# A change to a kernel

A Trainium2 kernel in raw Bass. Each change is traced through the code before it is run; then its result is given, and at the end why.

## The inputs

The reference program's inputs, by name, type and shape:

~~~text
x: float32 [4, 1024, 512]
ctx_1024: float32 [4, 1024, 512]
L0_xattn_Wq: float32 [512, 512]
L0_xattn_Wk: float32 [512, 512]
L0_xattn_Wv: float32 [512, 512]
L0_xattn_bv: float32 [512]
L0_xattn_Wo: float32 [512, 512]
L0_xattn_bo: float32 [512]
L0_ffn_controller: float32 [512, 32, 4]
L0_ffn_f1: float32 [512, 32, 4, 32]
L0_ffn_bias: float32 [32, 4, 32]
L0_ffn_f2: float32 [32, 4, 32, 512]
~~~

## The kernel

This version passes the check below. Parts that the changes do not touch are left out, as marked.

~~~python
from contextlib import ExitStack
import concourse.bass as bass
from concourse import mybir
F32 = mybir.dt.float32
F32R = mybir.dt.float32r
BF16 = mybir.dt.bfloat16
ALU = mybir.AluOpType
ACT = mybir.ActivationFunctionType
AX = mybir.AxisListType
P = 128
B, S, D = 4, 1024, 512
H, HD = 16, 32
HG = 4
NG = H // HG
T = B * S
CH = 512
NCH = T // CH
KD = D // P
TT = CH // P
E, ES = 32, 4
NE = E * ES
F = 32
GT = E
NGR = T // GT
E4 = NE // 4
EPS = 1e-5
# ... lines 27 to 30 left out
def scratch(nc):
    m = Plan()
    m.q_hi = nc.dram_tensor("q_hi", (NG, P, T), F32).ap()
    m.q_lo = nc.dram_tensor("q_lo", (NG, P, T), F32).ap()
    m.k_hi = nc.dram_tensor("k_hi", (NG, P, T), F32).ap()
    m.k_lo = nc.dram_tensor("k_lo", (NG, P, T), F32).ap()
    m.v = nc.dram_tensor("v_rows", (T, D), F32).ap()
# ... lines 38 to 43 stand in the diff
def project(nc, a, m):
    with ExitStack() as ctx:
        def sb(name, shape, dt):
            return ctx.enter_context(nc.sbuf_tensor(name, shape, dt))
        def sem(name):
            return ctx.enter_context(nc.semaphore(name))
        w_raw = sb("w_raw", [P, 3, KD, D], F32)
        w_hi = sb("w_hi", [P, 3, KD, D], F32R)
        w_lo = sb("w_lo", [P, 3, KD, D], F32R)
        bv_row = sb("bv_row", [P, D], F32)
        ident = sb("ident", [P, P], F32)
        x_in = sb("x_in", [P, TT, D], F32)
        xn = sb("xn", [P, TT, D], F32)
# ... lines 57 to 66 left out
        stats = sb("stats", [P, TT, 6], F32)
        mv = sb("mv", [P, TT, 2], F32)
        ve = sb("ve", [P, TT], F32)
        sd = sb("sd", [P, TT], F32)
        r0 = sb("r0", [P, TT], F32)
        r1 = sb("r1", [P, TT], F32)
        r2 = sb("r2", [P, TT], F32)
        rstd = sb("rstd", [P, TT], F32)
        gate = sb("gate", [P, 1], F32)
        bank = ctx.enter_context(nc.psum_tensor("p1_bank", [P, 8, 512], F32))
# ... lines 77 to 81 left out
        x_loaded = sem("x_loaded")
# ... lines 83 to 85 left out
        chain = sem("chain")
# ... lines 87 to 89 left out
        hi_done = sem("hi_done")
        lo_done = sem("lo_done")
# ... lines 92 to 101 left out
        CHAIN = 8
# ... lines 103 to 178 left out
                def link(c, n, ins):
                    ins.then_inc(chain, 1)
                    dve.wait_ge(chain, c * CHAIN + n)
# ... lines 182 to 295 left out
def attend(nc, a, m):
    NIT = B * NG
    ST = S // P
    SLOTS = 3
# ... lines 300 to 302 left out
    STEPS = [(0, 0), (0, 3), (0, 1), (0, 2)] + [(1, j) for j in (4, 0, 5, 1, 6, 2, 7, 3)]
    NS = len(STEPS)
# ... lines 305 to 307 left out
    EARLY = len(CHUNKS)
# ... lines 309 to 317 left out
    INVERT = {2: 1, 7: 0}
    DIVIDE = {4: 1, 8: 0}
# ... lines 320 to 348 left out
    RINGS = {}
    with ExitStack() as ctx:
        def sb(name, shape, dt):
            return ctx.enter_context(nc.sbuf_tensor(name, shape, dt))
        def sem(name):
            return ctx.enter_context(nc.semaphore(name))
        ks = [sb(f"k_stack{i}", [P, HG, S], F32R) for i in range(SLOTS)]
# ... lines 356 to 361 left out
        ident = sb("ident2", [P, P], F32)
# ... lines 363 to 374 left out
        bank = ctx.enter_context(nc.psum_tensor("p2_bank", [P, 8, 512], F32))
        SR, MR = 3, 3
        SB, MX, OB, DB = 0, 3, 6, 7
        const_in = sem("const_in")
# ... lines 379 to 432 left out
        def load(eng, it):
            done = loaded[it % SLOTS]
            load_q(eng, it, 0, done)
            load_k(eng, it, slice(0, S), done)
            load_q(eng, it, 1, done)
            load_v(eng, it)
        with nc.Block() as block:
# ... lines 440 to 559 left out
                def take(it, half):
                    act.wait_ge(step_done, it * NS + (4 if half == 0 else NS))
                    if it > 0:
                        act.wait_ge(divided, it * 2 + half - 1)
                    act.copy(o_sb[:, half], bank[:, OB]).then_inc(o_read, 1)
                    act.copy(d_sb[:, half], bank[:, DB]).then_inc(o_read, 1)
# ... lines 566 to 586 left out
            def _(pe):
# ... lines 588 to 641 left out
                def sums(k):
                    c0, w = SPAN[k][0] - CH * STEPS[k][0], SPAN[k][1]
                    for h in range(HG):
                        mm = pe.matmul(bank[h * HD:(h + 1) * HD, DB, c0:c0 + w], ones[:],
                                       pt[:, k % 2, h, 0:w], start=(k in (0, 4)), stop=(k in (3, NS - 1)),
                                       tile_position=(0, h * HD), skip_group_check=True)
                    mm.then_inc(step_done, 1)
# ... lines 649 to 666 left out
                pe.wait_ge(row_ready, SLOTS)
                for h in range(HG):
                    score(0, 0, h)
                for it in range(NIT):
                    for k in range(NS):
# ... lines 672 to 706 stand in the diff
        ve = sb("ve3", [P, 1], F32)
        sd = sb("sd3", [P, 1], F32)
        r0 = sb("r03", [P, 1], F32)
        r1 = sb("r13", [P, 1], F32)
        rstd = sb("rstd3", [P, 1], F32)
# ... lines 712 to 728 stand in the diff
        attended = sem("attended")
        x2_done = sem("x2_done")
# ... lines 731 to 738 stand in the diff
        tie_done = sem("tie_done")
# ... lines 740 to 1039 stand in the diff
    NJG = E4 // JG
    NK = DC * NJG
    NT = T // P
    UT = 4
    NU = NT // UT
    GQ = P // GT
    RAW = 3
    RING = 3
    YR = 3
    XR = 4
    TB = 6
    with ExitStack() as ctx:
        def sb(name, shape, dt):
            return ctx.enter_context(nc.sbuf_tensor(name, shape, dt))
        def sem(name):
            return ctx.enter_context(nc.semaphore(name))
        in_hi = sb("in_hi", [P, E4, NGR], F32R)
        in_lo = sb("in_lo", [P, E4, NGR], F32R)
        raw = sb("f2_raw", [P, RAW, 4, JG, P], F32)
# ... lines 1059 to 1062 left out
        pick = sb("pick_in", [P, NT, P], F32)
        x2 = sb("x2_in", [P, XR, UT, P], F32)
        ident = sb("ident4", [P, P], F32)
        bank = ctx.enter_context(nc.psum_tensor("p4_bank", [P, 8, 512], F32))
        ident_in = sem("ident4_in")
        raw_in = [sem(f"f2_in{i}") for i in range(RAW)]
# ... lines 1069 to 1071 left out
        in_hi_done = sem("in_hi_done")
        in_lo_done = sem("in_lo_done")
# ... lines 1074 to 1078 left out
        turned = sem("y_turned")
        rows_a = sem("y_rows_a")
        rows_v = sem("y_rows_v")
        summed = sem("summed")
# ... lines 1083 to 1087 left out
        with nc.Block() as block:
            @block.sync
            def _(sp):
# ... lines 1091 to 1120 left out
                for i in range(XR):
                    sp.wait_ge(stored[i], 16 * (DC * NU // XR))
            @block.gpsimd
            def _(pool):
                for k in range(NK):
                    pool.wait_ge(w_hi_done, k + 1)
                    if k >= RING:
                        pool.wait_ge(made, k - RING + 1)
                    pool.tensor_tensor(w_lo[:, k % RING], raw[:, k // 4 % RAW, k % 4], w_hi[:, k % RING].bitcast(F32),
                                       ALU.subtract).then_inc(w_lo_done, 1)
# ... lines 1131 to 1137 stand in the diff
                        act.wait_ge(made, k - RING + 1)
                    act.copy(w_hi[:, k % RING], raw[:, k // 4 % RAW, k % 4]).then_inc(w_hi_done, 1)
                def keep(k):
                    act.wait_ge(made, k + 1)
                    for q in (0, 2):
                        es = q * E4 + k % NJG * JG
                        act.copy(y_t[:, :, es:es + JG],
                                 bank[:, k % 2 * 4 + q].rearrange("p (e g) -> p g e", e=JG)).then_inc(kept_a, 1)
                def rows(v):
                    for n in (0, 2):
                        t = v * UT + n
                        act.wait_ge(turned, t + 1)
                        if n == 0 and v >= YR:
                            act.wait_ge(summed, v - YR + 1)
                        act.copy(y[:, v % YR, n * GQ:(n + 1) * GQ].rearrange("p g d -> p (g d)"),
                                 bank[:, t % NT % TB]).then_inc(rows_a, 1)
# ... lines 1154 to 1156 left out
                for c in range(DC):
# ... lines 1158 to 1163 left out
                            weight_hi(k + RING)
                    for u in range(NU):
                        rows(c * NU + u)
            @block.vector
# ... lines 1168 to 1176 stand in the diff
                        es = q * E4 + k % NJG * JG
                        dve.tensor_copy(y_t[:, :, es:es + JG],
                                        bank[:, k % 2 * 4 + q].rearrange("p (e g) -> p g e", e=JG)).then_inc(kept_v, 1)
                def rows(v):
                    for n in (1, 3):
                        t = v * UT + n
                        dve.wait_ge(turned, t + 1)
                        if n == 1 and v >= YR:
                            dve.wait_ge(summed, v - YR + 1)
                        dve.tensor_copy(y[:, v % YR, n * GQ:(n + 1) * GQ].rearrange("p g d -> p (g d)"),
                                        bank[:, t % NT % TB]).then_inc(rows_v, 1)
                def add(v):
                    dve.wait_ge(x_in[v % XR], 16 * (v // XR + 1))
                    dve.wait_ge(summed, v + 1)
                    out = x2[:, v % XR].rearrange("p n d -> p (n d)")
                    dve.tensor_tensor(out, bank[:, TB + v % 2], out, ALU.add).then_inc(added, 1)
# ... lines 1193 to 1206 left out
            def _(pe):
# ... lines 1208 to 1238 left out
                def combine(c, u):
# ... lines 1240 to 1246 left out
                    for n in range(UT):
                        for g in range(GQ):
                            mm = pe.matmul(bank[g * GT:(g + 1) * GT, TB + u % 2, n * P:(n + 1) * P],
                                           pick[:, u * UT + n, g * GT:(g + 1) * GT], y[:, v % YR, n * GQ + g],
                                           start=True, stop=True, tile_position=(0, g * GT))
                    mm.then_inc(summed, 1)
                for c in range(DC):
# ... lines 1254 to 1258 left out
                    pe.wait_ge(kept_v, (c + 1) * NJG * 2)
                    turn(c, 0)
                    turn(c, 1)
                    for u in range(NU):
# ... lines 1263 to 1277 stand in the diff
        return np.ascontiguousarray(np.asarray(x))
    i = inputs
    ctx = arr(i["ctx_1024"])
    r = np.arange(P)
    ban = np.where(r[:, None] >= r[None, :], np.float32(MASKED), np.float32(0))
    ban0 = ban.copy()
    ban0[0, 0] = 0.0
    out = {
# ... lines 1286 to 1289 left out
        "wv_t": arr(arr(i["L0_xattn_Wv"]).T),
        "wo_t": arr(arr(i["L0_xattn_Wo"]).T),
        "bv": arr(i["L0_xattn_bv"]),
        "bo": arr(i["L0_xattn_bo"]),
        "controller": arr(i["L0_ffn_controller"]).reshape(D, NE),
        "f1": arr(i["L0_ffn_f1"]).reshape(D, NE * F),
        "bias_col": arr(arr(i["L0_ffn_bias"]).reshape(4, E4, F).transpose(0, 2, 1)).reshape(P, E4),
        "f2": arr(arr(i["L0_ffn_f2"]).reshape(4, E4, F, KD, P).transpose(0, 2, 3, 1, 4)).reshape(P, KD, E4, P),
# ... lines 1298 to 1304 stand in the diff
    import numpy as np
    import concourse.bacc as bacc
    from concourse.bass_utils import run_bass_kernel_spmd
    nc = bacc.Bacc("TRN2", target_bir_lowering=False, num_devices=1)
    arrays, a = {}, Plan()
    for name, x in layout(**inputs).items():
        arrays["in_" + name] = x
        a.__dict__[name] = nc.dram_tensor("in_" + name, x.shape, mybir.dt.from_np(x.dtype), kind="ExternalInput").ap()
# ... lines 1313 to 1316 left out
~~~

## The check

Each version is built for the chip and then run in the instruction-level simulator with its race detector on. The run must end, and the outputs must be finite and agree with the reference within bounds. A version can fail by a data race, a semaphore race, a deadlock, NaN or inf, wrong values, a read of memory that it has not written, or a refusal by the build. The simulator fills memory that was never written with NaN and refuses most reads of bytes that still belong to an earlier tile. The race detector takes semaphore waits and drains, with what follows from them, as order. Queue order serves between TensorE's matmuls and transposes, except in the row-tile case below; on another engine it does not order a compute instruction's write after an earlier compute instruction's read, whatever the distance. It also counts as data races, when nothing orders them, two engines on one PSUM bank and 32-partition quadrant, reads included; two matmuls from different row tiles of one tiling mode into one bank and quadrant; and two Pool instructions in which different Q7 cores both read or both write the same 16 partitions, the cores being counted from each operand's start partition. A wait on an engine's compute instruction covers its earlier compute instructions. Most reads of SBUF or PSUM bytes last written under another tensor's name are refused, padding included.

## Change 1, to the kernel above

~~~diff
--- before.py
+++ after.py
@@ -38,6 +38,7 @@
     m.o = nc.dram_tensor("o_t", (NG, P, T), F32).ap()
     m.pick = nc.dram_tensor("pick_rows", (T // P, NE, P), F32).ap()
     m.x2 = nc.dram_tensor("x_mid", (T, D), F32).ap()
+    m.xn = nc.dram_tensor("x_mid_norm", (T, D), F32).ap()
     return m
 def held(eng, value):
     return value if isinstance(value, int) else eng.snap(value)
@@ -672,35 +673,30 @@
                         full_width(it, k)
                         values(it, k)
                         sums(k)
-def dispatch(nc, a, m, inner):
-    NT = S // P
-    GB = S // GT
+def route(nc, a, m, pick_tok):
+    NT = T // P
     GQ = P // GT
     CHAIN = 7
+    XR = 3
+    MID, END = 2, 3
     with ExitStack() as ctx:
         def sb(name, shape, dt):
             return ctx.enter_context(nc.sbuf_tensor(name, shape, dt))
         def sem(name):
             return ctx.enter_context(nc.semaphore(name))
-        f1 = sb("f1_sb", [P, KD, NE * F], F32)
-        disp = sb("disp_t", [P, KD, NE, GB], F32)
-        wo_raw = disp[:, 0, 0:NE // 2].rearrange("p e g -> p (e g)").rearrange("p (k n) -> p k n", k=KD)
+        wo_raw = sb("wo_raw", [P, KD, D], F32)
         wo_hi = sb("wo_hi", [P, KD, D], F32R)
         wo_lo = sb("wo_lo", [P, KD, D], F32R)
         ctl = sb("ctl", [P, KD, NE], F32)
         bo_row = sb("bo_row", [P, D], F32)
-        bias = sb("bias_sb", [P, E4], F32)
         ident = sb("ident3", [P, P], F32)
         tie = sb("tie", [P, GT], F32)
-        blocks = sb("blocks3", [P, GQ], F32)
-        o_raw = sb("o_raw", [P, 2, KD, P], F32)
-        o_hi = sb("o_hi", [P, 2, KD, P], F32R)
-        o_lo = sb("o_lo", [P, 2, KD, P], F32R)
-        xb = sb("xb", [P, 2, D], F32)
-        x2 = sb("x2", [P, 2, D], F32)
-        xn = sb("xn3", [P, D], F32)
-        xn_hi = sb("xn_hi", [P, 2, D], F32R)
-        xn_lo = sb("xn_lo", [P, 2, D], F32R)
+        o_raw = sb("o_raw", [P, XR, KD, P], F32)
+        o_hi = sb("o_hi", [P, XR, KD, P], F32R)
+        o_lo = sb("o_lo", [P, XR, KD, P], F32R)
+        xb = sb("xb", [P, XR, D], F32)
+        x2 = sb("x2", [P, XR, D], F32)
+        xn = sb("xn3", [P, XR, D], F32)
         xn_t = sb("xn_t", [P, 2, KD, P], F32)
         stats = sb("stats3", [P, 6], F32)
         mv = sb("mv3", [P, 2], F32)
@@ -712,17 +708,16 @@
         gate = sb("gate3", [P, 1], F32)
         logits = sb("logits", [P, P], F32)
         best = sb("best", [P, GQ], F32)
-        pick_t = sb("pick_t", [P, 2, P], F32)
-        pick = sb("pick", [P, 2, GQ, NE], F32R)
+        pick_t = sb("pick_t", [P, XR, P], F32)
         bank = ctx.enter_context(nc.psum_tensor("p3_bank", [P, 8, 512], F32))
-        A, TB, LB, DB, EB, FB = 0, 2, 3, 4, 5, (7, 4)
+        A, TB, LB, DB = 0, 2, 4, 6
         const_in = sem("c3_in")
-        f1_in = sem("f1_in")
         wo_split = sem("wo_split")
-        o_loaded = [sem(f"o_loaded{i}") for i in range(2)]
-        x_loaded = [sem(f"x3_loaded{i}") for i in range(2)]
-        x2_stored = [sem(f"x2_stored{i}") for i in range(2)]
-        pick_stored = [sem(f"pick_stored{i}") for i in range(2)]
+        o_loaded = [sem(f"o_loaded{i}") for i in range(XR)]
+        x_loaded = [sem(f"x3_loaded{i}") for i in range(XR)]
+        x2_stored = [sem(f"x2_stored{i}") for i in range(XR)]
+        xn_stored = [sem(f"xn_stored{i}") for i in range(XR)]
+        pick_stored = [sem(f"pick_stored{i}") for i in range(XR)]
         o_hi_done = sem("o_hi_done")
         o_lo_done = sem("o_lo_done")
         xb_done = sem("xb_done")
@@ -731,8 +726,6 @@
         chain = sem("chain3")
         sd_done = sem("sd3_done")
         xn_done = sem("xn3_done")
-        xn_hi_done = sem("xn3_hi_done")
-        xn_lo_done = sem("xn3_lo_done")
         turned = sem("turned")
         xn_t_done = sem("xn_t_done")
         routed = sem("routed")
@@ -740,300 +733,303 @@
         best_done = sem("best_done")
         pick_t_done = sem("pick_t_done")
         pick_turned = sem("pick_turned")
-        pick_done = sem("pick_done")
+        pick_kept = sem("pick_kept")
+        o_src = m.o.rearrange("g p (i s) -> i p g s", s=P)
+        x_src = a.x.rearrange("b s d -> (b s) d").rearrange("(i p) d -> i p d", p=P)
+        x2_dst = m.x2.rearrange("(i p) d -> i p d", p=P)
+        xn_dst = m.xn.rearrange("(i p) d -> i p d", p=P)
+        with nc.Block() as block:
+            @block.sync
+            def _(sp):
+                sp.dma_start(wo_raw[:], a.wo_t.rearrange("(k p) n -> p k n", p=P)).then_inc(const_in, 16)
+                def load(i):
+                    if i >= XR:
+                        sp.wait_ge(o_lo_done, i - XR + 1)
+                    sp.dma_start(o_raw[:, i % XR], o_src[i]).then_inc(o_loaded[i % XR], 16)
+                    if i >= XR:
+                        sp.wait_ge(x2_done, i - XR + 1)
+                    sp.dma_start(xb[:, i % XR], x_src[i]).then_inc(x_loaded[i % XR], 16)
+                load(0)
+                for dst, src in ((bo_row[:], a.bo.unsqueeze(0).broadcast_to([P, D])),
+                                 (ident[:], a.ident), (ctl[:], a.controller.rearrange("(k p) n -> p k n", p=P)),
+                                 (tie[:], a.tie_row.unsqueeze(0).broadcast_to([P, GT]))):
+                    sp.dma_start(dst, src).then_inc(const_in, 16)
+                for i in range(1, NT):
+                    load(i)
+            @block.gpsimd
+            def _(pool):
+                pool.wait_ge(const_in, 16 * 5)
+                for i in range(NT):
+                    pool.wait_ge(o_hi_done, i + 1)
+                    if i >= XR:
+                        pool.wait_ge(attended, i - XR + 1)
+                    pool.tensor_tensor(o_lo[:, i % XR], o_raw[:, i % XR], o_hi[:, i % XR].bitcast(F32),
+                                       ALU.subtract).then_inc(o_lo_done, 1)
+                    pool.wait_ge(x_loaded[i % XR], (i // XR) * 16 + 16)
+                    pool.tensor_tensor(xb[:, i % XR], xb[:, i % XR], bo_row[:], ALU.add).then_inc(xb_done, 1)
+            @block.scalar
+            def _(act):
+                act.wait_ge(const_in, 16 * 5)
+                act.copy(wo_hi[:], wo_raw[:]).then_inc(wo_split, 1)
+                def o_part(i):
+                    act.wait_ge(o_loaded[i % XR], (i // XR) * 16 + 16)
+                    if i >= XR:
+                        act.wait_ge(attended, i - XR + 1)
+                    act.copy(o_hi[:, i % XR], o_raw[:, i % XR]).then_inc(o_hi_done, 1)
+                o_part(0)
+                o_part(1)
+                for s in range(NT + END):
+                    mid, end = s - MID, s - END
+                    if s + 2 < NT:
+                        o_part(s + 2)
+                    if 0 <= mid < NT:
+                        act.wait_ge(turned, mid + 1)
+                        if mid >= 2:
+                            act.wait_ge(routed, mid - 1)
+                        act.copy(xn_t[:, mid % 2], bank[:, TB + mid % 2]).then_inc(xn_t_done, 1)
+                    if s < NT:
+                        act.wait_ge(chain, s * CHAIN + 3)
+                        act.activation(sd[:], ve[:], ACT.Sqrt).then_inc(sd_done, 1)
+                        act.dma_start(x2_dst[s], x2[:, s % XR]).then_inc(x2_stored[s % XR], 16)
+                    if 0 <= end:
+                        act.wait_ge(pick_turned, end + 1)
+                        act.copy(pick_tok[:, end], bank[:, DB + end % 2, 0:NE]).then_inc(pick_kept, 1)
+                        act.dma_start(m.pick[end], pick_t[:, end % XR]).then_inc(pick_stored[end % XR], 16)
+                    if s < NT:
+                        act.wait_ge(xn_done, s + 1)
+                        act.dma_start(xn_dst[s], xn[:, s % XR]).then_inc(xn_stored[s % XR], 16)
+                for u in range(XR):
+                    n = len(range(u, NT, XR))
+                    act.wait_ge(x2_stored[u], 16 * n)
+                    act.wait_ge(xn_stored[u], 16 * n)
+                    act.wait_ge(pick_stored[u], 16 * n)
+            @block.vector
+            def _(dve):
+                dve.wait_ge(const_in, 16 * 5)
+                dve.wait_ge(wo_split, 1)
+                dve.tensor_tensor(wo_lo[:], wo_raw[:], wo_hi[:].bitcast(F32), ALU.subtract).then_inc(wo_split, 1)
+                def link(i, n, ins):
+                    ins.then_inc(chain, 1)
+                    dve.wait_ge(chain, i * CHAIN + n)
+                grouped = "p (g t) -> p g t"
+                def choose(i):
+                    dve.wait_ge(routed, i + 1)
+                    if i > 0:
+                        dve.wait_ge(pick_t_done, i)
+                    dve.tensor_tensor(logits[:].rearrange(grouped, g=GQ),
+                                      bank[:, LB + i % 2, 0:P].rearrange(grouped, g=GQ),
+                                      tie[:].unsqueeze(1).broadcast_to([P, GQ, GT]),
+                                      ALU.add).then_inc(tie_done, 1)
+                    dve.wait_ge(tie_done, i + 1)
+                    dve.tensor_reduce(best[:], logits[:].rearrange(grouped, g=GQ), AX.X,
+                                      ALU.max).then_inc(best_done, 1)
+                    if i >= XR:
+                        dve.wait_ge(pick_stored[i % XR], (i // XR) * 16)
+                        dve.wait_ge(pick_turned, i - XR + 1)
+                    dve.wait_ge(best_done, i + 1)
+                    dve.tensor_tensor(pick_t[:, i % XR].rearrange(grouped, g=GQ),
+                                      logits[:].rearrange(grouped, g=GQ),
+                                      best[:].unsqueeze(2).broadcast_to([P, GQ, GT]),
+                                      ALU.is_equal).then_inc(pick_t_done, 1)
+                def normalize(i):
+                    dve.wait_ge(attended, i + 1)
+                    dve.wait_ge(xb_done, i + 1)
+                    if i >= XR:
+                        dve.wait_ge(x2_stored[i % XR], (i // XR) * 16)
+                    dve.tensor_tensor(x2[:, i % XR], bank[:, A + i % 2], xb[:, i % XR],
+                                      ALU.add).then_inc(x2_done, 1)
+                    dve.wait_ge(x2_done, i + 1)
+                    link(i, 1, dve.bn_stats(stats[:], x2[:, i % XR]))
+                    dve.memset(gate[:], 0.0)
+                    link(i, 2, dve.bn_aggr(mv[:], stats[:]))
+                    dve.tensor_scalar(ve[:], mv[:, 1:2], EPS, None, ALU.add).then_inc(chain, 1)
+                def apply(i):
+                    dve.wait_ge(sd_done, i + 1)
+                    link(i, 4, dve.reciprocal(r0[:], sd[:]))
+                    link(i, 5, dve.scalar_tensor_tensor(r1[:], r0[:], r0[:, 0:1], ve[:], ALU.mult, ALU.mult))
+                    link(i, 6, dve.tensor_scalar(r1[:], r1[:], -0.5, 1.5, ALU.mult, ALU.add))
+                    link(i, 7, dve.tensor_tensor(rstd[:], r0[:], r1[:], ALU.mult))
+                    if i >= XR:
+                        dve.wait_ge(xn_stored[i % XR], (i // XR) * 16)
+                        dve.wait_ge(turned, i - XR + 1)
+                    dve.tensor_scalar(xn[:, i % XR], x2[:, i % XR], mv[:, 0:1], rstd[:], ALU.subtract,
+                                      ALU.mult).then_inc(xn_done, 1)
+                for s in range(NT + MID):
+                    if s < NT:
+                        normalize(s)
+                    if s >= MID:
+                        choose(s - MID)
+                    if s < NT:
+                        apply(s)
+            @block.tensor
+            def _(pe):
+                pe.wait_ge(wo_split, 2)
+                def project_out(i, ks):
+                    for k in ks:
+                        oh, ol = o_hi[:, i % XR, k], o_lo[:, i % XR, k]
+                        pe.matmul(bank[:, A + i % 2], oh, wo_hi[:, k], start=(k == 0), stop=False)
+                        pe.matmul(bank[:, A + i % 2], oh, wo_lo[:, k], start=False, stop=False)
+                        mm = pe.matmul(bank[:, A + i % 2], ol, wo_hi[:, k], start=False, stop=(k == KD - 1))
+                    return mm
+                for s in range(NT + END):
+                    mid, end = s - MID, s - END
+                    if s < NT:
+                        pe.wait_ge(o_lo_done, s + 1)
+                        if s >= 2:
+                            pe.wait_ge(x2_done, s - 1)
+                        project_out(s, range(0, KD // 2))
+                    if 0 <= mid < NT:
+                        pe.wait_ge(xn_done, mid + 1)
+                        if mid >= 2:
+                            pe.wait_ge(xn_t_done, mid - 1)
+                        for k in range(KD):
+                            mm = pe.transpose(bank[:, TB + mid % 2, k * P:(k + 1) * P], xn[:, mid % XR, k * P:(k + 1) * P],
+                                              ident[:])
+                        mm.then_inc(turned, 1)
+                    if s < NT:
+                        project_out(s, range(KD // 2, KD)).then_inc(attended, 1)
+                    if 0 <= end:
+                        pe.wait_ge(pick_t_done, end + 1)
+                        if end >= 2:
+                            pe.wait_ge(pick_kept, end - 1)
+                        pe.transpose(bank[:, DB + end % 2, 0:P], pick_t[:, end % XR], ident[:]).then_inc(pick_turned, 1)
+                    if 0 <= mid < NT:
+                        pe.wait_ge(xn_t_done, mid + 1)
+                        if mid >= 2:
+                            pe.wait_ge(tie_done, mid - 1)
+                        for k in range(KD):
+                            mm = pe.matmul(bank[:, LB + mid % 2, 0:P], ctl[:, k], xn_t[:, mid % 2, k],
+                                           start=(k == 0), stop=(k == KD - 1))
+                        mm.then_inc(routed, 1)
+def dispatch(nc, a, m, pick_tok, inner):
+    NT = T // P
+    GQ = P // GT
+    TS = 4
+    SETS = NT // TS
+    EQ = 4
+    NQ = E4 // EQ
+    with ExitStack() as ctx:
+        def sb(name, shape, dt):
+            return ctx.enter_context(nc.sbuf_tensor(name, shape, dt))
+        def sem(name):
+            return ctx.enter_context(nc.semaphore(name))
+        raw = sb("xn_raw", [P, 2, NT, P], F32)
+        x_hi = sb("xn_hi", [P, NT, P], F32R)
+        x_lo = sb("xn_lo", [P, NT, P], F32R)
+        f1 = sb("f1_sb", [P, 2, NE, F], F32)
+        disp = sb("disp_t", [P, NE, NGR], F32)
+        bias = sb("bias_sb", [P, E4], F32)
+        bank = ctx.enter_context(nc.psum_tensor("p3b_bank", [P, 8, 512], F32))
+        bias_in = sem("bias_in")
+        raw_in = [sem(f"xn_raw_in{i}") for i in range(2)]
+        f1_in = [sem(f"f1_in{i}") for i in range(2)]
+        hi_done = sem("xd_hi_done")
+        lo_done = sem("xd_lo_done")
         gathered = sem("gathered")
         taken_a = sem("taken_a")
         taken_v = sem("taken_v")
         hidden = sem("hidden")
-        biased = sem("biased")
-        relued = sem("relued")
-        o_src = m.o.rearrange("g p (i s) -> i p g s", s=P)
-        x_src = a.x.rearrange("b s d -> (b s) d").rearrange("(i p) d -> i p d", p=P)
-        x2_dst = m.x2.rearrange("(i p) d -> i p d", p=P)
+        summed = sem("inner_summed")
+        xn_src = m.xn.rearrange("(i p) (k d) -> k p i d", p=P, d=P)
+        f1_src = a.f1.rearrange("(k p) (e f) -> k p e f", p=P, f=F)
         with nc.Block() as block:
             @block.sync
             def _(sp):
-                for dst, src in ((wo_raw, a.wo_t.rearrange("(k p) n -> p k n", p=P)),
-                                 (ident[:], a.ident), (ctl[:], a.controller.rearrange("(k p) n -> p k n", p=P)),
-                                 (bo_row[:], a.bo.unsqueeze(0).broadcast_to([P, D])),
-                                 (tie[:], a.tie_row.unsqueeze(0).broadcast_to([P, GT])),
-                                 (blocks[:], a.block_cols), (bias[:], a.bias_col)):
-                    sp.dma_start(dst, src).then_inc(const_in, 16)
-                def load(i, n, first):
-                    tile, free = held(sp, i), held(sp, i - 1)
-                    if not (first and n < 2):
-                        sp.wait_ge(o_lo_done, free)
-                    sp.dma_start(o_raw[:, n % 2], o_src[tile]).then_inc(o_loaded[n % 2], 16)
-                    if not (first and n < 2):
-                        sp.wait_ge(x2_done, free)
-                    sp.dma_start(xb[:, n % 2], x_src[tile]).then_inc(x_loaded[n % 2], 16)
-                load(0, 0, True)
-                load(1, 1, True)
-                sp.dma_start(f1[:], a.f1.rearrange("(k p) n -> p k n", p=P)).then_inc(f1_in, 16)
-                for n in range(2, NT):
-                    load(n, n, True)
-                with sp.Fori(1, B) as b:
-                    for n in range(NT):
-                        load(b * NT + n, n, False)
-            def stages(b, n):
-                known = isinstance(b, int)
-                return (not (known and b == B), not (known and b == 0 and n < 1) and not (known and b == B and n > 0),
-                        not (known and b == 0 and n < 2))
+                def load(k):
+                    if k >= 2:
+                        sp.wait_ge(lo_done, (k - 1) * SETS)
+                    for h in range(2):
+                        sp.dma_start(raw[:, k % 2, h * NT // 2:(h + 1) * NT // 2], xn_src[k, :, h * NT // 2:(h + 1) * NT // 2]
+                                     ).then_inc(raw_in[k % 2], 16)
+                    if k >= 2:
+                        sp.wait_ge(hidden, (k - 1) * NQ)
+                    sp.dma_start(f1[:, k % 2], f1_src[k]).then_inc(f1_in[k % 2], 16)
+                load(0)
+                sp.dma_start(bias[:], a.bias_col).then_inc(bias_in, 16)
+                for k in range(1, KD):
+                    load(k)
             @block.gpsimd
             def _(pool):
-                pool.wait_ge(const_in, 16 * 7)
-                def o_part(b, n):
-                    pool.wait_ge(o_hi_done, b * NT + n + 1)
-                    pool.tensor_tensor(o_lo[:, n % 2], o_raw[:, n % 2], o_hi[:, n % 2].bitcast(F32),
-                                       ALU.subtract).then_inc(o_lo_done, 1)
-                def x_part(b, n):
-                    pool.wait_ge(x_loaded[n % 2], (b * (NT // 2) + n // 2) * 16 + 16)
-                    pool.tensor_tensor(xb[:, n % 2], xb[:, n % 2], bo_row[:], ALU.add).then_inc(xb_done, 1)
-                def body(b, first, last):
-                    for n in range(NT):
-                        i = b * NT + n
-                        if n < NT - 1 or not last:
-                            o_part(b + (n + 1) // NT, (n + 1) % NT)
-                            x_part(b + (n + 1) // NT, (n + 1) % NT)
-                        pool.wait_ge(xn_hi_done, i + 1)
-                        if not (first and n < 2):
-                            pool.wait_ge(gathered, (i - 1) * KD)
-                        pool.tensor_tensor(xn_lo[:, n % 2], xn[:], xn_hi[:, n % 2].bitcast(F32),
-                                           ALU.subtract).then_inc(xn_lo_done, 1)
-                o_part(0, 0)
-                x_part(0, 0)
-                body(0, True, False)
-                with pool.Fori(1, B - 1) as b:
-                    body(b, False, False)
-                body(B - 1, False, True)
+                for k in range(KD):
+                    for n in range(SETS):
+                        part = slice(n * TS, (n + 1) * TS)
+                        pool.wait_ge(hi_done, k * SETS + n + 1)
+                        if k > 0:
+                            pool.wait_ge(gathered, (k - 1) * SETS + n + 1)
+                        pool.tensor_tensor(x_lo[:, part], raw[:, k % 2, part], x_hi[:, part].bitcast(F32),
+                                           ALU.subtract).then_inc(lo_done, 1)
+            def rows(n):
+                return (disp[:, :, n * TS * GQ:(n + 1) * TS * GQ].rearrange("p e (t g) -> p e t g", g=GQ),
+                        bank[:, n % 2 * GQ:(n % 2 + 1) * GQ].rearrange("p g (t e) -> p e t g", t=TS))
             @block.scalar
             def _(act):
-                act.wait_ge(const_in, 16 * 7)
-                act.copy(wo_hi[:], wo_raw).then_inc(wo_split, 1)
-                def o_part(b, n, first):
-                    act.wait_ge(o_loaded[n % 2], (b * (NT // 2) + n // 2) * 16 + 16)
-                    if not (first and n < 2):
-                        act.wait_ge(attended, b * NT + n - 1)
-                    act.copy(o_hi[:, n % 2], o_raw[:, n % 2]).then_inc(o_hi_done, 1)
-                def take(b, n, k):
-                    act.wait_ge(gathered, (b * NT + n - 2) * KD + k + 1)
-                    if n == 2 and k == 0 and not (isinstance(b, int) and b == 0):
-                        act.wait_ge(hidden, b * 2)
-                    to = (n - 2) % NT
-                    act.copy(disp[:, k, :, to * GQ:(to + 1) * GQ].rearrange("p e g -> p g e"),
-                             bank[:, EB + k % 2].rearrange("p (g e) -> p g e", g=GQ)).then_inc(taken_a, 1)
-                def slot(b, n, first, last):
-                    i = b * NT + n
-                    head, middle, tail = stages(b, n)
-                    if head and not (last and n == NT - 1):
-                        o_part(b + (n + 1) // NT, (n + 1) % NT, first and n < 1)
-                    if middle:
-                        act.wait_ge(turned, i)
-                        if not (first and n < 3):
-                            act.wait_ge(routed, i - 2)
-                        act.copy(xn_t[:, (n - 1) % 2], bank[:, TB]).then_inc(xn_t_done, 1)
-                    if tail:
-                        take(b, n, 0)
-                    if head:
-                        act.wait_ge(chain, i * CHAIN + 3)
-                        act.activation(sd[:], ve[:], ACT.Sqrt).then_inc(sd_done, 1)
-                    if tail:
-                        take(b, n, 2)
-                        take(b, n, 3)
-                        act.dma_start(m.pick[i - 2], pick_t[:, n % 2]).then_inc(pick_stored[n % 2], 16)
-                    if head:
-                        act.dma_start(x2_dst[i], x2[:, n % 2]).then_inc(x2_stored[n % 2], 16)
-                        act.wait_ge(xn_done, i + 1)
-                        if not (first and n < 2):
-                            act.wait_ge(gathered, (i - 1) * KD)
-                        act.copy(xn_hi[:, n % 2], xn[:]).then_inc(xn_hi_done, 1)
-                o_part(0, 0, True)
-                for n in range(NT):
-                    slot(0, n, True, False)
-                with act.Fori(1, B - 1) as b:
-                    for n in range(NT):
-                        slot(b, n, False, False)
-                for n in range(NT):
-                    slot(B - 1, n, False, True)
-                for n in range(2):
-                    slot(B, n, False, True)
-                for u in range(2):
-                    act.wait_ge(x2_stored[u], 16 * B * NT // 2)
-                    act.wait_ge(pick_stored[u], 16 * B * NT // 2)
+                def high(k, n):
+                    part = slice(n * TS, (n + 1) * TS)
+                    act.wait_ge(raw_in[k % 2], (k // 2) * 32 + 32)
+                    if k > 0:
+                        act.wait_ge(gathered, (k - 1) * SETS + n + 1)
+                        act.wait_ge(lo_done, (k - 1) * SETS + n + 1)
+                    act.copy(x_hi[:, part], raw[:, k % 2, part]).then_inc(hi_done, 1)
+                for n in range(SETS):
+                    high(0, n)
+                for k in range(KD):
+                    for n in range(0, SETS, 2):
+                        act.wait_ge(gathered, k * SETS + n + 1)
+                        if k > 0 and n == 0:
+                            act.wait_ge(hidden, k * NQ)
+                        act.copy(*rows(n)).then_inc(taken_a, 1)
+                        if k + 1 < KD:
+                            for h in range(max(n - 1, 0), n + 1):
+                                high(k + 1, h)
+                    if k + 1 < KD:
+                        high(k + 1, SETS - 1)
             @block.vector
             def _(dve):
-                dve.wait_ge(const_in, 16 * 7)
-                dve.wait_ge(wo_split, 1)
-                dve.tensor_tensor(wo_lo[:], wo_raw, wo_hi[:].bitcast(F32), ALU.subtract).then_inc(wo_split, 1)
-                def link(i, n, ins):
-                    ins.then_inc(chain, 1)
-                    dve.wait_ge(chain, i * CHAIN + n)
-                grouped = "p (g t) -> p g t"
-                def choose(b, i, n, first):
-                    dve.wait_ge(routed, i - 1)
-                    if not (first and n == 2):
-                        dve.wait_ge(pick_t_done, i - 2)
-                    dve.tensor_tensor(logits[:].rearrange(grouped, g=GQ),
-                                      bank[:, LB, 0:P].rearrange(grouped, g=GQ),
-                                      tie[:].unsqueeze(1).broadcast_to([P, GQ, GT]),
-                                      ALU.add).then_inc(tie_done, 1)
-                    dve.wait_ge(tie_done, i - 1)
-                    dve.tensor_reduce(best[:], logits[:].rearrange(grouped, g=GQ), AX.X,
-                                      ALU.max).then_inc(best_done, 1)
-                    if not (first and n < 4):
-                        dve.wait_ge(pick_stored[n % 2], (b * (NT // 2) + (n - 2) // 2) * 16)
-                        dve.wait_ge(pick_turned, i - 3)
-                    dve.wait_ge(best_done, i - 1)
-                    dve.tensor_tensor(pick_t[:, n % 2].rearrange(grouped, g=GQ),
-                                      logits[:].rearrange(grouped, g=GQ),
-                                      best[:].unsqueeze(2).broadcast_to([P, GQ, GT]),
-                                      ALU.is_equal).then_inc(pick_t_done, 1)
-                    dve.wait_ge(pick_turned, i - 1)
-                    if not (first and n < 4):
-                        dve.wait_ge(gathered, (i - 3) * KD)
-                    dve.tensor_tensor(pick[:, n % 2],
-                                      bank[:, DB, 0:NE].unsqueeze(1).broadcast_to([P, GQ, NE]),
-                                      blocks[:].unsqueeze(2).broadcast_to([P, GQ, NE]),
-                                      ALU.mult).then_inc(pick_done, 1)
-                def slot(b, n, first):
-                    i = b * NT + n
-                    head, _, tail = stages(b, n)
-                    if tail:
-                        choose(b, i, n, first)
-                    if head:
-                        dve.wait_ge(attended, i + 1)
-                        dve.wait_ge(xb_done, i + 1)
-                        if not (first and n < 2):
-                            dve.wait_ge(x2_stored[n % 2], (b * (NT // 2) + n // 2) * 16)
-                        dve.tensor_tensor(x2[:, n % 2], bank[:, A + n % 2], xb[:, n % 2],
-                                          ALU.add).then_inc(x2_done, 1)
-                        dve.wait_ge(x2_done, i + 1)
-                        link(i, 1, dve.bn_stats(stats[:], x2[:, n % 2]))
-                        dve.memset(gate[:], 0.0)
-                        link(i, 2, dve.bn_aggr(mv[:], stats[:]))
-                        dve.tensor_scalar(ve[:], mv[:, 1:2], EPS, None, ALU.add).then_inc(chain, 1)
-                    if tail:
-                        dve.wait_ge(gathered, (i - 2) * KD + 2)
-                        to = (n - 2) % NT
-                        dve.tensor_copy(disp[:, 1, :, to * GQ:(to + 1) * GQ].rearrange("p e g -> p g e"),
-                                        bank[:, EB + 1].rearrange("p (g e) -> p g e", g=GQ)).then_inc(taken_v, 1)
-                    if head:
-                        dve.wait_ge(sd_done, i + 1)
-                        link(i, 4, dve.reciprocal(r0[:], sd[:]))
-                        link(i, 5, dve.scalar_tensor_tensor(r1[:], r0[:], r0[:, 0:1], ve[:], ALU.mult, ALU.mult))
-                        link(i, 6, dve.tensor_scalar(r1[:], r1[:], -0.5, 1.5, ALU.mult, ALU.add))
-                        link(i, 7, dve.tensor_tensor(rstd[:], r0[:], r1[:], ALU.mult))
-                        if not (first and n < 1):
-                            dve.wait_ge(xn_lo_done, i)
-                            dve.wait_ge(turned, i)
-                        dve.tensor_scalar(xn[:], x2[:, n % 2], mv[:, 0:1], rstd[:], ALU.subtract,
-                                          ALU.mult).then_inc(xn_done, 1)
-                    if n == 1 and not first:
-                        layer_one(b)
-                def layer_one(b):
-                    for half in range(2):
-                        es = slice(half * (E4 // 2), (half + 1) * (E4 // 2))
-                        dve.wait_ge(hidden, b * 2 + half - 1)
-                        to = inner[:, es, :].rearrange("p e (b g) -> p b e g", b=B)[:, b - 1]
-                        dve.tensor_tensor(to, bank[:, FB[half]].rearrange("p (e g) -> p e g", g=GB),
-                                          bias[:, es].unsqueeze(2).broadcast_to([P, E4 // 2, GB]),
-                                          ALU.add).then_inc(biased, 1)
-                        dve.wait_ge(biased, b * 2 + half - 1)
-                        dve.tensor_scalar(to, to, 0.0, None, ALU.max).then_inc(relued, 1)
-                for n in range(NT):
-                    slot(0, n, True)
-                with dve.Fori(1, B) as b:
-                    for n in range(NT):
-                        slot(b, n, False)
-                for n in range(2):
-                    slot(B, n, False)
+                dve.wait_ge(bias_in, 16)
+                for k in range(KD):
+                    for n in range(1, SETS, 2):
+                        dve.wait_ge(gathered, k * SETS + n + 1)
+                        if k > 0 and n == 1:
+                            dve.wait_ge(hidden, k * NQ)
+                        dve.tensor_copy(*rows(n)).then_inc(taken_v, 1)
+                    for n in range(NQ):
+                        part = inner[:, n * EQ:(n + 1) * EQ]
+                        got = bank[:, n].rearrange("p (e g) -> p e g", e=EQ)
+                        dve.wait_ge(hidden, k * NQ + n + 1)
+                        if k == 0:
+                            dve.tensor_tensor(part, got, bias[:, n * EQ:(n + 1) * EQ].unsqueeze(2).broadcast_to([P, EQ, NGR]),
+                                              ALU.add).then_inc(summed, 1)
+                        else:
+                            dve.wait_ge(summed, (k - 1) * NQ + n + 1)
+                            dve.tensor_tensor(part, got, part, ALU.add).then_inc(summed, 1)
             @block.tensor
             def _(pe):
-                pe.wait_ge(wo_split, 2)
-                def project_out(n, ks):
-                    for k in ks:
-                        oh, ol = o_hi[:, n % 2, k], o_lo[:, n % 2, k]
-                        pe.matmul(bank[:, A + n % 2], oh, wo_hi[:, k], start=(k == 0), stop=False)
-                        pe.matmul(bank[:, A + n % 2], oh, wo_lo[:, k], start=False, stop=False)
-                        mm = pe.matmul(bank[:, A + n % 2], ol, wo_hi[:, k], start=False, stop=(k == KD - 1))
-                    return mm
-                def gather(i, n, first, ks):
-                    for k in ks:
-                        oldest = first and n == 2
-                        if k == 0 and not oldest:
-                            pe.wait_ge(taken_a, (i - 2) * 3 - 1)
-                        if k == 1 and not oldest:
-                            pe.wait_ge(taken_a, (i - 2) * 3)
-                        if k == 2:
-                            pe.wait_ge(taken_a, (i - 2) * 3 + 1)
-                        if k == 3:
-                            pe.wait_ge(taken_v, i - 1)
-                        out = bank[:, EB + k % 2]
-                        rhs = pick[:, n % 2].rearrange("p g e -> p (g e)")
-                        pe.matmul(out, xn_hi[:, n % 2, k * P:(k + 1) * P], rhs, start=True, stop=False)
-                        pe.matmul(out, xn_lo[:, n % 2, k * P:(k + 1) * P], rhs, start=False,
-                                  stop=True).then_inc(gathered, 1)
-                def slot(b, n, first):
-                    i = b * NT + n
-                    head, middle, tail = stages(b, n)
-                    if head:
-                        pe.wait_ge(o_lo_done, i + 1)
-                        if not (first and n < 2):
-                            pe.wait_ge(x2_done, i - 1)
-                        project_out(n, range(0, KD // 2))
-                    if tail:
-                        pe.wait_ge(pick_t_done, i - 1)
-                        if n == 2 and not first:
-                            pe.wait_ge(biased, b * 2)
-                        if not (first and n == 2):
-                            pe.wait_ge(pick_done, i - 2)
-                        pe.transpose(bank[:, DB, 0:P], pick_t[:, n % 2], ident[:]).then_inc(pick_turned, 1)
-                    if head:
-                        project_out(n, range(KD // 2, KD)).then_inc(attended, 1)
-                    if middle:
-                        pe.wait_ge(xn_done, i)
-                        if not (first and n == 1):
-                            pe.wait_ge(xn_t_done, i - 1)
-                        for k in range(KD):
-                            mm = pe.transpose(bank[:, TB, k * P:(k + 1) * P], xn[:, k * P:(k + 1) * P], ident[:])
-                        mm.then_inc(turned, 1)
-                    if tail:
-                        pe.wait_ge(xn_lo_done, i - 1)
-                        pe.wait_ge(pick_done, i - 1)
-                        gather(i, n, first, (0, 1))
-                    if middle:
-                        pe.wait_ge(xn_t_done, i)
-                        if not (first and n == 1):
-                            pe.wait_ge(tie_done, i - 1)
-                        for k in range(KD):
-                            mm = pe.matmul(bank[:, LB, 0:P], ctl[:, k], xn_t[:, (n - 1) % 2, k],
-                                           start=(k == 0), stop=(k == KD - 1))
-                        mm.then_inc(routed, 1)
-                    if tail:
-                        gather(i, n, first, (2, 3))
-                    if n == 1 and not first:
-                        layer_one(b)
-                def layer_one(b):
-                    pe.wait_ge(f1_in, 16)
-                    pe.wait_ge(taken_a, b * NT * 3)
-                    pe.wait_ge(taken_v, b * NT)
-                    for half in range(2):
-                        for e in range(E4 // 2):
-                            for k in range(KD):
-                                for q in range(4):
-                                    es = q * E4 + half * (E4 // 2) + e
-                                    mm = pe.matmul(bank[q * F:(q + 1) * F, FB[half], e * GB:(e + 1) * GB],
-                                                   f1[:, k, es * F:(es + 1) * F], disp[:, k, es],
-                                                   start=(k == 0), stop=(k == KD - 1), tile_position=(0, q * F),
-                                                   skip_group_check=True)
+                for k in range(KD):
+                    for n in range(SETS):
+                        pe.wait_ge(lo_done, k * SETS + n + 1)
+                        if n >= 2:
+                            pe.wait_ge((taken_a, taken_v)[n % 2], k * SETS // 2 + n // 2)
+                        elif k > 0:
+                            pe.wait_ge(summed, (k - 1) * NQ + (n + 1) * GQ)
+                        for t in range(TS):
+                            i = n * TS + t
+                            for x in (x_hi, x_lo):
+                                for g in range(GQ):
+                                    part = slice(g * GT, (g + 1) * GT)
+                                    mm = pe.matmul(bank[:, n % 2 * GQ + g, t * NE:(t + 1) * NE], x[part, i], pick_tok[part, i],
+                                                   start=x is x_hi, stop=x is x_lo, tile_position=(g * GT, 0))
+                        mm.then_inc(gathered, 1)
+                    pe.wait_ge(f1_in[k % 2], (k // 2) * 16 + 16)
+                    pe.wait_ge(taken_a, (k + 1) * SETS // 2)
+                    pe.wait_ge(taken_v, (k + 1) * SETS // 2)
+                    for n in range(NQ):
+                        for e in range(EQ):
+                            for q in range(4):
+                                es = q * E4 + n * EQ + e
+                                mm = pe.matmul(bank[q * F:(q + 1) * F, n, e * NGR:(e + 1) * NGR],
+                                               f1[:, k % 2, es], disp[:, es], start=True, stop=True,
+                                               tile_position=(0, q * F), skip_group_check=True)
                         mm.then_inc(hidden, 1)
-                for n in range(NT):
-                    slot(0, n, True)
-                with pe.Fori(1, B) as b:
-                    for n in range(NT):
-                        slot(b, n, False)
-                for n in range(2):
-                    slot(B, n, False)
 def expand(nc, a, m, inner):
     DC = D // P
     JG = 4
@@ -1131,7 +1127,8 @@
             @block.scalar
             def _(act):
                 def values_hi(g):
-                    act.copy(in_hi[:, g * JG:(g + 1) * JG], inner[:, g * JG:(g + 1) * JG]).then_inc(in_hi_done, 1)
+                    act.activation(in_hi[:, g * JG:(g + 1) * JG], inner[:, g * JG:(g + 1) * JG],
+                                   ACT.Relu).then_inc(in_hi_done, 1)
                 def weight_hi(k):
                     act.wait_ge(raw_in[k // 4 % RAW], 16 * (k // 4 // RAW + 1))
                     if k >= RING:
@@ -1168,9 +1165,9 @@
             def _(dve):
                 def values_lo(g):
                     dve.wait_ge(in_hi_done, g + 1)
-                    dve.tensor_tensor(in_lo[:, g * JG:(g + 1) * JG], inner[:, g * JG:(g + 1) * JG],
-                                      in_hi[:, g * JG:(g + 1) * JG].bitcast(F32),
-                                      ALU.subtract).then_inc(in_lo_done, 1)
+                    dve.scalar_tensor_tensor(in_lo[:, g * JG:(g + 1) * JG], inner[:, g * JG:(g + 1) * JG], 0.0,
+                                             in_hi[:, g * JG:(g + 1) * JG].bitcast(F32), ALU.max,
+                                             ALU.subtract).then_inc(in_lo_done, 1)
                 def keep(k):
                     dve.wait_ge(made, k + 1)
                     for q in (1, 3):
@@ -1263,15 +1260,14 @@
                         combine(c, u)
                         if u + 2 < NU:
                             turn(c, u + 2)
-def build(nc, a, m, phases=(1, 2, 3, 4)):
-    if 1 in phases:
-        project(nc, a, m)
-    if 2 in phases:
-        attend(nc, a, m)
+def build(nc, a, m):
+    project(nc, a, m)
+    attend(nc, a, m)
     with nc.sbuf_tensor("inner", [P, E4, NGR], F32) as inner:
-        for n, phase in ((3, dispatch), (4, expand)):
-            if n in phases:
-                phase(nc, a, m, inner)
+        with nc.sbuf_tensor("pick_tok", [P, T // P, NE], F32R) as pick_tok:
+            route(nc, a, m, pick_tok)
+            dispatch(nc, a, m, pick_tok, inner)
+        expand(nc, a, m, inner)
 def layout(**inputs):
     import numpy as np
     def arr(x):
@@ -1298,7 +1294,6 @@
         "ident": np.eye(P, dtype=np.float32),
         "mask_st": arr(np.stack([ban.T, ban0.T])),
         "tie_row": np.linspace(0.0, 1e-6, GT, dtype=np.float32),
-        "block_cols": arr((r[:, None] // 32 == np.arange(4)[None, :]).astype(np.float32)),
     }
     return out
 def kernel(**inputs):
~~~

### Trace

1. Hunks in order.
- scratch: adds the DRAM tensor `m.xn` (T, D).
- `dispatch` head becomes `route`: NT = 32, XR = 3, MID = 2, END = 3. `wo_raw` gets its own tensor; `o_*`, `xb`, `x2`, `xn` become three-slot rings.
- `pick_t` has three slots; banks A = 0,1, TB = 2,3, LB = 4,5, DB = 6,7; adds `xn_stored`.
- Drops `xn_hi_done`, `xn_lo_done`.
- New `route` body; new `dispatch` with `raw`, `x_hi`, `x_lo`, `f1`, `disp`, row-tiled gather matmuls on banks 0 to 7, layer-one matmuls on banks 0 to 7, accumulation into `inner`.
- `expand`: Relu moves into `values_hi` and `values_lo`.
- `build`: `pick_tok` F32R [P, 32, 128] spans `route` and `dispatch`.
- `layout`: drops `block_cols`.

2. `route`, const_in. Five DMAs increment it (`wo_raw`, `bo_row`, `ident`, `ctl`, `tie`); every wait is `16 * 5`, the full count. PE reaches `ident` and `ctl` through `wo_split` 2, which follows the DVE wait on const_in.

3. `route`, input rings. `o_raw` slot i%3 is reloaded after `o_lo_done >= i-2`: Pool's subtract for tile i-3, which waited on `o_hi_done`, so both readers are finished. `xb` is reloaded after `x2_done >= i-2`. `o_hi` and `o_lo` for tile i wait on `attended >= i-2`. Load counts: i = 4 is the second load of slot 1 and waits 32. Each next DMA on a slot's semaphore follows the consumer's wait.

4. `route`, deadlock? ACT at s = 1 runs `o_part(3)`, needing `attended >= 1` and load 3 (`o_lo_done >= 1`). PE's tile 0 needs only `o_lo_done >= 1`. At s = 5 ACT's `o_part(7)` needs `attended >= 5`, PE step 4, which first needs `xn_done >= 3`, `xn_t_done >= 1` and `x2_done >= 3`, all fed by ACT steps up to 2. ACT's `turned >= 4` needs PE step 5's transposes, behind `o_lo_done >= 6` (`o_part(5)`, ACT step 3) and PE step 4's `xn_t_done >= 3` (ACT step 4). DVE `choose(3)` at s = 5 needs `routed >= 4` from the end of PE step 5, which needs `attended` only from itself, `pick_t_done >= 3` (DVE step 4) and ACT's `xn_t` copy, issued before its Sqrt. ACT's `pick_turned >= 3` comes from the same PE step. No cycle appears.

5. `route`, stores. `act.dma_start(x2_dst[s], ...)` follows the wait `chain >= 7s+3`, which comes after `x2_done`. DVE overwrites `x2` slot after `x2_stored >= (i//3)*16`; its own earlier read in `apply(i-3)` precedes chain increments that DVE waited on since. `m.pick[end]` follows `pick_turned`, hence `pick_t_done`. Final counts are 11, 11, 10 for slots 0, 1, 2, matching `len(range(u, 32, 3))`.

6. `route`, statistics. `ve` is rewritten in `normalize(s+1)` after DVE waited `sd_done >= s+1` and link 5. `sd` is rewritten after `chain >= 7(s+1)+3`, past link 4 of tile s. `mv` is read by the `xn` instruction of tile s and rewritten by `bn_aggr` of s+1 after `x2_done >= s+2`, a later DVE instruction, so the read is covered. `best` and `logits` sit behind `pick_t_done >= i`.

7. `route`, banks. A+s%2 is rewritten after `x2_done >= s-1`; TB after `xn_t_done >= mid-1`; LB after `tie_done >= mid-1`; DB after `pick_kept >= end-1`. `xn_t` slot waits `routed >= mid-1`. Each bank has one reader engine, and the two halves of `project_out` have only other banks between them.

8. `dispatch`, space per partition: `inner` 16, `pick_tok` 16, `raw` 32, `x_hi` 16, `x_lo` 16, `f1` 32, `disp` 64 KiB, `bias` 128 B: 192 KiB and 128 B. The Trainium skill's page "SBUF — State Buffer" gives about 208 KiB usable, so it fits. `route` is near 85 KiB.

9. `dispatch`, gather banks. SETS = 8, NQ = 8. Row tile g writes bank `n%2*4+g`, so different row tiles never share a bank. Each matmul output is 128 partitions by 128 columns at `t*NE`. Order per bank: hi (start) then lo for t, then the next t; a later start clears bits, not data, of finished groups. Operands are both F32R at partitions 32g, matching `tile_position=(g*GT, 0)`. Is a 32-row float32r tile legal? The Trainium skill does not say. `pick_tok` holds 0 or 1, written by ACT in `route` under its own name for all 32 tiles.

10. Gather waits. n = 2, k = 0: `taken_a >= 1`, the copy of set 0; n = 3: `taken_v >= 1`; k = 1, n = 7: `4+3 = 7`, set 5 of k = 1. For k = 1, n = 0: `summed >= 4` frees banks 0 to 3; n = 1: `summed >= 8`. Layer one waits `taken_a`, `taken_v >= 4(k+1)`, and `gathered` completion follows from them, so the change of tiling on a bank is ordered. ACT reads banks 0 to 3 while PE writes 4 to 7 and DVE reads 4 to 7 only after `gathered`. ACT's read of banks 0 to 3 at k = 1 follows `gathered 9`, hence `summed >= 4`; DVE's remaining reads are banks 4 to 7.

11. `disp` writes. ACT and DVE write disjoint column ranges of 16, interleaved over e; for k > 0 both wait `hidden >= 8k`. Column `n*16 + t*4 + g` is group (4n+t)*4+g, the global group index. The source view `p g (t e) -> p e t g` has three free dims, bank step 512 elements for g; "SBUF — State Buffer" reports PSUM steps of 2 KiB reaching the next bank in the same partition, and here the tensor's row is all eight banks.

12. `raw_in`. Two DMAs per k share one semaphore; waits are 32 and 64, full counts. Load 2 waits `lo_done >= 8`, which follows `hi_done >= 8` and ACT's wait of 32. ACT's `high` order for k+1: 0; 1, 2; 3, 4; 5, 6; 7, eight increments in order. `high(k+1, h)` needs `gathered >= 8k+h+1` with h ≤ n, already met; `high(k+1, 7)` needs set 7, which needs `taken_v` only. `high(2, 0)` needs load 2, behind SP's load 1 and `lo_done >= 8`. Load 3 sits behind `hidden >= 8`, met after k = 0. `f1` slot reuse at k = 3 waits `hidden >= 16`. No cycle.

13. Layer one. Output `[32, 128]` at partitions 32q, columns `e*128`, with single-matmul groups. `inner` set n is written at k = 0 with bias, then updated after `summed >= 8(k-1)+n+1`. Bank n's rewrite in layer one at k follows the gather waits of step 10. The layout (partition q*32+f, expert e, global group) equals the old `inner`. The Relu now happens in `expand`: `in_lo = max(inner, 0) - in_hi`, consistent with `in_hi`. The `values_*` call sites are left out.

14. Weighing. No race, cycle or wrong index follows from the printed lines. The riskiest new access is ACT's four-bank copy `rows(n)` against PE's reuse of those banks, closed by `pe.wait_ge((taken_a, taken_v)[n % 2], ...)` and the `summed` wait. The residual risk is a build refusal of row-tiled float32r matmuls or the F32R Relu output. The forecast is a pass.

Verdict before the run: it passes the check (chance of passing: 62 in 100).

### Result

The version passed the check. It also gave the right result on a Trainium2 chip.

## Why change 1 passed

A near version failed with a data race:

~~~text
PsumBankConflict: PSUM bank conflict (core 0): Activation READ(p3b_bank) and the earlier PE WRITE(p3b_bank) both use PSUM bank 0, partitions 0-31, and nothing orders them: the earlier instruction is PE instruction #5085 and engine Activation is only synchronized with PE instructions through #5072.
Prior Instruction I-14997 :  PE Matmult out=[dt.float32@p3b_bank_set+384:[[4096, 128], [1, 128]]] in=[dt.float32r@pick_tok_set+384:[[4096, 32], [1, 128]], dt.float32r@xn_lo_set+384:[[4096, 32], [1, 128]]] start_tensor_calc=False stop_tensor_calc=True tile_size=(32, 128) tile_position=(0, 0) 
[cut]
~~~

From that version to this one (the hunks that bear on the fault; 3 others are left out):

~~~diff
--- before.py
+++ after.py
@@ -954,45 +952,48 @@
             def _(pool):
                 for k in range(KD):
-                    for n in range(NS):
-                        part = slice(n * SPLIT, (n + 1) * SPLIT)
-                        pool.wait_ge(hi_done, k * NS + n + 1)
+                    for n in range(SETS):
+                        part = slice(n * TS, (n + 1) * TS)
+                        pool.wait_ge(hi_done, k * SETS + n + 1)
                         if k > 0:
-                            pool.wait_ge(gathered, (k - 1) * PAIRS + (n + 1) * SPLIT // 2)
+                            pool.wait_ge(gathered, (k - 1) * SETS + n + 1)
                         pool.tensor_tensor(x_lo[:, part], raw[:, k % 2, part], x_hi[:, part].bitcast(F32),
                                            ALU.subtract).then_inc(lo_done, 1)
-            def take(k, p):
-                return (disp[:, :, p * 2 * GQ:(p + 1) * 2 * GQ].rearrange("p e (t g) -> p e t g", g=GQ),
-                        bank[:, PB:PB + GQ, p % 2 * 256:(p % 2 + 1) * 256].rearrange("p g (t e) -> p e t g", t=2))
+            def rows(n):
+                return (disp[:, :, n * TS * GQ:(n + 1) * TS * GQ].rearrange("p e (t g) -> p e t g", g=GQ),
+                        bank[:, n % 2 * GQ:(n % 2 + 1) * GQ].rearrange("p g (t e) -> p e t g", t=TS))
             @block.scalar
             def _(act):
                 def high(k, n):
-                    part = slice(n * SPLIT, (n + 1) * SPLIT)
+                    part = slice(n * TS, (n + 1) * TS)
                     act.wait_ge(raw_in[k % 2], (k // 2) * 32 + 32)
                     if k > 0:
-                        act.wait_ge(gathered, (k - 1) * PAIRS + (n + 1) * SPLIT // 2)
+                        act.wait_ge(gathered, (k - 1) * SETS + n + 1)
+                        act.wait_ge(lo_done, (k - 1) * SETS + n + 1)
                     act.copy(x_hi[:, part], raw[:, k % 2, part]).then_inc(hi_done, 1)
-                for n in range(NS):
+                for n in range(SETS):
                     high(0, n)
                 for k in range(KD):
-                    for p in range(0, PAIRS, 2):
-                        act.wait_ge(gathered, k * PAIRS + p + 1)
-                        if k > 0 and p == 0:
+                    for n in range(0, SETS, 2):
+                        act.wait_ge(gathered, k * SETS + n + 1)
+                        if k > 0 and n == 0:
                             act.wait_ge(hidden, k * NQ)
-                        act.copy(*take(k, p)).then_inc(taken_a, 1)
-                        if k + 1 < KD and p % 4 == 2:
-                            high(k + 1, p // 4 * 2)
-                            high(k + 1, p // 4 * 2 + 1)
+                        act.copy(*rows(n)).then_inc(taken_a, 1)
+                        if k + 1 < KD:
+                            for h in range(max(n - 1, 0), n + 1):
+                                high(k + 1, h)
+                    if k + 1 < KD:
+                        high(k + 1, SETS - 1)
             @block.vector
             def _(dve):
                 dve.wait_ge(bias_in, 16)
                 for k in range(KD):
-                    for p in range(1, PAIRS, 2):
-                        dve.wait_ge(gathered, k * PAIRS + p + 1)
-                        if k > 0 and p == 1:
+                    for n in range(1, SETS, 2):
+                        dve.wait_ge(gathered, k * SETS + n + 1)
+                        if k > 0 and n == 1:
                             dve.wait_ge(hidden, k * NQ)
-                        dve.tensor_copy(*take(k, p)).then_inc(taken_v, 1)
+                        dve.tensor_copy(*rows(n)).then_inc(taken_v, 1)
                     for n in range(NQ):
                         part = inner[:, n * EQ:(n + 1) * EQ]
-                        got = bank[:, HB + n % 4].rearrange("p (e g) -> p e g", e=EQ)
+                        got = bank[:, n].rearrange("p (e g) -> p e g", e=EQ)
                         dve.wait_ge(hidden, k * NQ + n + 1)
                         if k == 0:
@@ -1005,30 +1006,26 @@
             def _(pe):
                 for k in range(KD):
-                    for p in range(PAIRS):
-                        if p % 2 == 0:
-                            pe.wait_ge(lo_done, k * NS + p // 2 + 1)
-                        n = k * PAIRS + p - 2
-                        if n >= 0:
-                            pe.wait_ge((taken_a, taken_v)[n % 2], n // 2 + 1)
-                        for t in range(2):
-                            i = p * 2 + t
+                    for n in range(SETS):
+                        pe.wait_ge(lo_done, k * SETS + n + 1)
+                        if n >= 2:
+                            pe.wait_ge((taken_a, taken_v)[n % 2], k * SETS // 2 + n // 2)
+                        elif k > 0:
+                            pe.wait_ge(summed, (k - 1) * NQ + (n + 1) * GQ)
+                        for t in range(TS):
+                            i = n * TS + t
                             for x in (x_hi, x_lo):
                                 for g in range(GQ):
                                     part = slice(g * GT, (g + 1) * GT)
-                                    at = p % 2 * 256 + t * NE
-                                    mm = pe.matmul(bank[:, PB + g, at:at + NE], x[part, i], pick_tok[part, i],
+                                    mm = pe.matmul(bank[:, n % 2 * GQ + g, t * NE:(t + 1) * NE], x[part, i], pick_tok[part, i],
                                                    start=x is x_hi, stop=x is x_lo, tile_position=(g * GT, 0))
                         mm.then_inc(gathered, 1)
                     pe.wait_ge(f1_in[k % 2], (k // 2) * 16 + 16)
-                    pe.wait_ge(taken_a, (k + 1) * PAIRS // 2)
-                    pe.wait_ge(taken_v, (k + 1) * PAIRS // 2)
+                    pe.wait_ge(taken_a, (k + 1) * SETS // 2)
+                    pe.wait_ge(taken_v, (k + 1) * SETS // 2)
                     for n in range(NQ):
-                        old = k * NQ + n - 4
-                        if old >= 0:
-                            pe.wait_ge(summed, old + 1)
                         for e in range(EQ):
                             for q in range(4):
                                 es = q * E4 + n * EQ + e
-                                mm = pe.matmul(bank[q * F:(q + 1) * F, HB + n % 4, e * NGR:(e + 1) * NGR],
+                                mm = pe.matmul(bank[q * F:(q + 1) * F, n, e * NGR:(e + 1) * NGR],
                                                f1[:, k % 2, es], disp[:, es], start=True, stop=True,
                                                tile_position=(0, q * F), skip_group_check=True)
~~~

The easiest place to break is the double buffering of the gather output in `dispatch`. Two engines on one PSUM bank and 32-partition quadrant need an order, even at disjoint columns. The Trainium skill's page "PSUM — Partial Sum Buffer" states this rule, and the message agrees with it.

The near version alternated by column half inside the same four banks, with `at = p % 2 * 256 + t * NE`. The named matmul writes at +384 from `xn_lo` +384 at tile position (0, 0): pair 1, t = 1, g = 0, the 13th of that pair's 16 matmuls, and 5085 − 5072 = 13. The ACT read is likely the copy of pair 0, columns 0 to 255 of the same banks, which waited only on pair 0's `gathered`.

The passing version alternates whole banks. PE writes `bank[:, n % 2 * GQ + g, ...]` and `rows(n)` reads the same four, so set n+1 fills the other four during the copy. Reuse is ordered by `pe.wait_ge((taken_a, taken_v)[n % 2], k * SETS // 2 + n // 2)`. Layer one now uses all eight banks, so sets 0 and 1 of k > 0 wait for `summed` at `(k - 1) * NQ + (n + 1) * GQ`, which is 4 and 8 at k = 1.

The trace in hindsight. Steps 9 and 10 decided it: alternate sets use separate banks, reused behind `taken_a`, `taken_v` and `summed`.

False steps, none affecting the outcome:
- Step 4, "needs only `o_lo_done >= 1`": it also needs `wo_split >= 2`.
- Step 8, "`route` is near 85 KiB": its own tensors total about 71 KiB, about 103 KiB with `inner` and `pick_tok`.
- Step 12, set 7 "needs `taken_v` only": it also waits `lo_done >= 8k+8`.

Step 13 rested on left-out lines for the `values_*` call sites. The build accepted the row-tiled float32r matmuls and the F32R Relu output, and the chip run gave the right result.

To carry over. When a change double-buffers matmul output in PSUM, check that the half being evacuated and the half being written lie in different banks or quadrants, not merely different columns. When two phases share banks, check that each first write waits on the other phase's last read.
